# A change to a kernel

A Trainium2 kernel in raw Bass. Each change is traced through the code before it is run; then its result is given, and at the end why.

## The inputs

From the reference program:

~~~python
kernel_name = 'mk_seq_preln_d1_jaxref_r8_961147'
_drawn_inputs = setup_inputs
def setup_inputs(seed: int=0):
    np.random.seed(seed)
    _w = jnp.asarray
    def _L0_attn_setup():
        import jax, jax.numpy as jnp
        import numpy as np
        import math
        B, S, DM = (1, 256, 512)
        H, HKV, HD = (32, 8, 128)
        EPS = 1e-06
        NEG_INF = -1e+30
        def _alibi_slopes(n_heads: int) -> np.ndarray:
            start = 2 ** (-2 ** (-(math.log2(n_heads) - 3)))
            return np.array([start * start ** i for i in range(n_heads)], dtype=np.float32)
        def _rmsnorm(t, w):
            tf = t.astype(jnp.float32)
            inv = jax.lax.rsqrt(jnp.mean(tf * tf, axis=-1, keepdims=True) + EPS)
            return (tf * inv * w).astype(t.dtype)
        key = jax.random.key(seed)
        ks = jax.random.split(key, 5)
        std = 0.02
        return {'x': jax.random.normal(ks[0], (B, S, DM), dtype=jnp.float32), 'Wq': jax.random.normal(ks[1], (H * HD, DM), dtype=jnp.float32) * std, 'Wk': jax.random.normal(ks[2], (HKV * HD, DM), dtype=jnp.float32) * std, 'Wv': jax.random.normal(ks[3], (HKV * HD, DM), dtype=jnp.float32) * std, 'Wo': jax.random.normal(ks[4], (H * HD, DM), dtype=jnp.float32).T * (std / math.sqrt(2 * 32)), 'q_norm_w': jnp.ones((HD,), dtype=jnp.float32), 'k_norm_w': jnp.ones((HD,), dtype=jnp.float32)}
    _L0_attn_in = _L0_attn_setup()
    def _L0_ffn_setup():
        import jax, jax.numpy as jnp
        import numpy as np
        ALPHA = 32
        R = 16
        SCALING = ALPHA / R
        key = jax.random.key(seed)
        k1, k2, k3, k4 = jax.random.split(key, 4)
        B_, S, D = (4, 256, 512)
        H, r, O = (8, R, 512)
        x = jax.random.normal(k1, (B_, S, D), dtype=jnp.float32)
        A = jax.random.normal(k2, (H, r, D), dtype=jnp.float32) * 0.02
        Bm = jax.random.normal(k3, (H, O, r), dtype=jnp.float32) * 0.02
        Wr = jax.random.normal(k4, (H, D), dtype=jnp.float32) * 0.02
        br = jnp.zeros((H,), dtype=jnp.float32)
        return {'x': x, 'A': A, 'B': Bm, 'Wr': Wr, 'br': br}
    _L0_ffn_in = _L0_ffn_setup()
    _d = {'L0_attn_x': _L0_attn_in['x'], 'L0_attn_Wq': _L0_attn_in['Wq'], 'L0_attn_Wk': _L0_attn_in['Wk'], 'L0_attn_Wv': _L0_attn_in['Wv'], 'L0_attn_Wo': _L0_attn_in['Wo'], 'L0_attn_q_norm_w': _L0_attn_in['q_norm_w'], 'L0_attn_k_norm_w': _L0_attn_in['k_norm_w'], 'L0_ffn_A': _L0_ffn_in['A'], 'L0_ffn_B': _L0_ffn_in['B'], 'L0_ffn_Wr': _L0_ffn_in['Wr'], 'L0_ffn_br': _L0_ffn_in['br']}
    _x0 = _d['L0_attn_x']
    _d['L0_attn_x'] = jax.random.normal(jax.random.fold_in(jax.random.key(seed), 1), (2, 1024, 512), dtype=_x0.dtype)
    del _x0
    return _d
def setup_inputs(seed=0):
    import zlib
    import numpy as np
    out = dict(_drawn_inputs(seed))
    spreads = {'L0_attn_q_norm_w': (1.0, 0.6), 'L0_attn_k_norm_w': (1.0, 0.6), 'L0_ffn_br': (0.0, 0.1)}
    factors = {'L0_attn_Wq': 3.269, 'L0_attn_Wk': 3.268}
    for name, (base, spread) in spreads.items():
        noise = np.random.default_rng([zlib.crc32(name.encode()), seed]).standard_normal(out[name].shape)
        drawn = base * np.exp(spread * noise) if base else spread * noise
        out[name] = jnp.asarray(drawn.astype(out[name].dtype))
    for name, factor in factors.items():
        out[name] = (out[name] * factor).astype(out[name].dtype)
    return out
~~~

## The kernel

This version passes the check below. Parts that the changes do not touch are left out, as marked.

~~~python
import itertools
import math
from contextlib import ExitStack
import numpy as np
import concourse.bass as bass
from concourse import mybir
ALU = mybir.AluOpType
ACT = mybir.ActivationFunctionType
F32 = mybir.dt.float32
F32R = mybir.dt.float32r
P = 128
LN_EPS = 1e-5
# ... lines 13 to 19 left out
def attention_lora_block(nc, x, Wq, Wk, Wv, Wo, q_norm_w, k_norm_w, A, B, Wr, br, out):
    NB, S, DM = x.shape
    HD = q_norm_w.shape[0]
    H = Wq.shape[0] // HD
    NG = Wk.shape[0] // HD
    G = H // NG
    NE, RK, _ = A.shape
    NT = S // P
    C = DM // P
# ... lines 29 to 32 left out
    RING = 3
    LAG = RING - 1
    def q_parts(s):
        return [("q_part", s, c) for c in range(C)] + [("square_q", s)]
    def step(s, following):
        more_q = range(1, NT + 2 if following else NT)
        n = s
        turn = [("turn", "p", s - 1, j) for j in range(n)]
        value = [("values", s - 1, j) for j in range(n)]
        middle = [[turn[j + LAG], value[j]] for j in range(n - LAG)]
        last = value[max(0, n - LAG):]
        m = len(middle)
        cuts = [0, (m + 2) // 3, (2 * m + 2) // 3, m]
        part = [sum(middle[cuts[i]:cuts[i + 1]], []) for i in range(3)]
        weights = [[], [], [], []]
        if s == 0:
            weights = [[("turn", "wo", 0), ("turn", "wo", 1)], [("turn", "wo", 2)], [("turn", "wo", 3)], []]
        if following and NT - 4 <= s < NT - 2:
            weights[1] = [("turn", "wkv", s - (NT - 4))]
        if following and s == NT - 2:
            weights = [[("turn", "wq", 0)], [("turn", "wq", 1)], [("turn", "wq", 2), ("turn", "wq", 3)], []]
        plan = [("scores", s, 0)]
        plan += [("y", s - 2)] if s >= 2 else []
        plan += weights[0] + [("exp", s, 0)] + turn[:1]
        plan += [("scores", s, 1)] + turn[1:LAG] + part[0][:2] + [("exp", s, 1)] + weights[1] + part[0][2:]
        plan += [("scores", s, 2), ("invert", s, 0)] + part[1][:2] + weights[2] + [("exp", s, 2)]
        plan += [("normalise", s, 0), ("normalise", s, 1)] + part[1][2:]
        plan += [("norm_q", s + 1)] if s + 1 in more_q else []
        plan += [("scores", s, 3)] + part[2][:2] + weights[3] + [("exp", s, 3)] + part[2][2:]
        plan += [("turn", "q", s + 1)] if s + 1 in more_q else []
        q = q_parts(s + 2) if s + 2 in more_q and s + 2 < NT + 2 - (s == NT - 1) else []
        plan += q[:1] + last[:-1] + q[1:2] + [("invert", s, 1), ("normalise", s, 2), ("normalise", s, 3)] + last[-1:]
        return plan + q[2:] + ([("inv_q", s + 2)] if q else [])
    def tail(following):
        n, s = NT, NT - 1
        turn = [("turn", "p", s, j) for j in range(n)]
        value = [("values", s, j) for j in range(n)]
        pair = [[turn[j + LAG], value[j]] for j in range(n - LAG)]
        if not following:
            return [("y", NT - 2)] + turn[:LAG] + sum(pair, []) + value[n - LAG:] + [("y", NT - 1)]
        plan = [("kv", 0), ("y", NT - 2)] + turn[:LAG] + [("kv", 1)] + pair[0] + pair[1] + [("kv", 2)]
        plan += pair[2] + [("kv", 3), ("inv_k",)] + pair[3] + [("table", 0)] + pair[4] + pair[5]
        plan += value[n - 2:] + [("norm_k",)] + q_parts(NT + 1)[:2] + [("split_v",)] + q_parts(NT + 1)[2:]
        return plan + [("inv_q", NT + 1), ("turn", "k", 0), ("turn", "k", 1), ("table", 1), ("y", NT - 1), ("table", 2), ("table", 3)]
    PREPARE = ([("turn", "wkv", i) for i in range(C // 2)] + [("turn", "wq", c) for c in range(C)]
               + [("table", 0)] + [("kv", i) for i in range(NT // 2)] + [("inv_k",)] + q_parts(NT) + [("inv_q", NT)]
# ... lines 79 to 85 stand in the diff
            UNIT_X[i], n = n, n + 1
        if 0 <= i - 3 < NT:
            UNIT_LOW[i - 3], n = n, n + 1
    def signals(kind):
        return tuple(sum(x[0] == kind for x in plan) for plan in (PREPARE, GROUP, LAST_GROUP))
    q_counts = tuple(sum(x[0] == "q_part" and x[2] == C - 1 for x in plan) for plan in (PREPARE, GROUP, LAST_GROUP))
    COUNTS = {
        "turned": (3, NT, *signals("turn"), 2 * NT),
        "hi_done": (0, NT, *signals("turn"), 0),
        "lo_done": (3, NT, *signals("turn"), 2 * NT),
        "ln_stats": (0, NT, 0, 0, 0, NT), "ln_moments": (0, NT, 0, 0, 0, NT), "ln_var_eps": (0, 2, 0, 0, 0, 2),
        "ln_rstd": (0, 2, 0, 0, 0, 2), "xn_ready": (0, NT, 0, 0, 0, NT),
# ... lines 98 to 114 left out
    def batch_at(name, b):
        pro, ln, prep, grp, last, ffn = COUNTS[name]
# ... lines 117 to 121 left out
    def group_at(name, b, g):
        pro, ln, prep, grp, last, ffn = COUNTS[name]
        return batch_at(name, b) + g * grp + (ln + prep)
    def ffn_at(name, b):
        pro, ln, prep, grp, last, ffn = COUNTS[name]
        return batch_at(name, b) + (ln + prep + (NG - 1) * grp + last)
# ... lines 128 to 131 left out
    def follow(work, plan):
        for kind, *what in plan:
            if kind in work:
                work[kind](*what)
    with ExitStack() as ctx:
        def sb(name, shape, dt=F32):
# ... lines 138 to 140 left out
        def sem(name):
            return ctx.enter_context(nc.semaphore(name))
# ... lines 143 to 159 left out
        bias = sb("bias", [P, G, S])
# ... lines 161 to 166 left out
        oT_hi = sb("oT_hi", [P, G, P], F32R)
        oT_lo = sb("oT_lo", [P, G, P], F32R)
        arT = sb("arT", [P, C, P + NE])
        bT = sb("bT", [P, DM])
# ... lines 171 to 176 left out
        wq_norm = sb("wq_norm", [P, 1])
        wk_norm = sb("wk_norm", [P, 1])
        wk_scaled = sb("wk_scaled", [P, 1])
        br_row = sb("br_row", [P, NE])
        stats = sb("stats", [P, NT, 6])
        moments = sb("moments", [P, NT, 2])
        var_eps = sb("var_eps", [P, NT])
        rstd = sb("rstd", [P, NT])
# ... lines 185 to 193 left out
        f_neg_max = sb("f_neg_max", [P, NT])
        f_sum = sb("f_sum", [P, NT])
        f_inv_t = sb("f_inv_t", [P, NT])
        slots = probs[:].rearrange("p a h s -> p (a h) s")
        kv_raw = probs[:, 0, 0:2, :].rearrange("p a (t d) -> p (a t) d", d=2 * HD)
        k_norm = probs[:, 0, 2, :].rearrange("p (t d) -> p t d", d=HD)
        x_normed = slots[:, :, 0:DM]
# ... lines 201 to 209 stand in the diff
        turn_ps = [psum(f"turn_ps{i}", [P, 512]) for i in range(RING)]
        q_ps = psum("q_ps", [P, 512])
        o_ps = psum("o_ps", [P, 512])
        y_ps = psum("y_ps", [P, 512])
        sems = {name: sem(name) for name in COUNTS}
        ident_ready = sem("ident_ready")
        rel_ready = sem("rel_ready")
        tables_ready = sem("tables_ready")
        wk_scaled_ready = sem("wk_scaled_ready")
# ... lines 219 to 225 stand in the diff
        stored = sem("stored")
        block = ctx.enter_context(nc.Block())
        def run_plans(engine, run, b, with_group=False):
            def prepared(name):
                return prepare_at(name, b) + (COUNTS[name][2] - COUNTS[name][3])
            run(PREPARE, prepared, lambda name: prepare_at(name, b), *([0] if with_group else []))
            with engine.Fori(0, NG - 1) as g:
                run(GROUP, lambda name: group_at(name, b, g), lambda name: group_at(name, b, g),
                    *([g + 1] if with_group else []))
            run(LAST_GROUP, lambda name: group_at(name, b, NG - 1), lambda name: group_at(name, b, NG - 1),
                *([NG - 1] if with_group else []))
        @block.sync
        def _(sp):
            x_v = x.rearrange("b (t p) d -> b p t d", p=P)
            out_v = out.rearrange("b (t p) d -> b p t d", p=P)
# ... lines 241 to 244 left out
            def load_wqkv(g):
                sp.dma_start(wkv_raw[:, 0, :], wk_v[g]).then_inc(wkv_loaded, 16)
                sp.dma_start(wkv_raw[:, 1, :], wv_v[g]).then_inc(wkv_loaded, 16)
                sp.dma_start(wq_raw[:], wq_v[g]).then_inc(wq_loaded, 16)
            def load_wo(g):
                sp.dma_start(wo_raw[:], wo_v[g]).then_inc(wo_loaded, 16)
            wo_turned = units(GROUP)["wo", G - 1] + 1
            def load_next(b, g, following):
                sp.wait_ge(sems["turned"], group_at("turned", b, g))
# ... lines 254 to 267 stand in the diff
                with sp.Fori(0, NG - 1) as g:
# ... lines 269 to 287 stand in the diff
                act.wait_ge(sems["turned"], base + unit + 1)
                if scale is None:
                    nc.scalar.activation(target, source, ACT.Copy).then_inc(sems["hi_done"], 1)
                else:
                    nc.scalar.activation(target, source, ACT.Copy, scale=scale).then_inc(sems["hi_done"], 1)
            with act.Fori(0, NB) as b:
                base = ln_at("turned", b)
                for t in range(NT):
                    high(base, t, xnT_hi[:, :, t * P:(t + 1) * P],
                         turn_ps[t % RING][:].rearrange("p (c n) -> p c n", c=C))
                def run(plan, at, start):
                    unit_of = units(plan)
                    base = start("turned")
                    def turn(what, *which):
                        unit = unit_of[(what, *which)]
                        bank = turn_ps[unit % RING][:]
                        if what == "p":
                            high(base, unit, pT_hi[:, piece(*which) % RING, :], bank)
                        elif what == "q":
                            high(base, unit, qT_hi[:, which[0] % 2].rearrange("p h n -> p (h n)"), bank, wq_norm[:])
                        elif what == "k":
                            high(base, unit, kT_hi[:, which[0] * 512:(which[0] + 1) * 512], bank, wk_scaled[:])
                        elif what == "wkv":
                            i = which[0]
                            high(base, unit, wkvT_hi[:, 2 * i:2 * i + 2, :].rearrange("p c n -> p (c n)"), bank)
                        elif what == "wq":
                            high(base, unit, wqT_hi[:, which[0], :], bank)
                        elif what == "wo":
                            high(base, unit, woT_hi[:, which[0], :], bank)
                    def exp(s, h):
                        n = s * G + h
                        L = (s + 1) * P
                        act.wait_ge(sems["s_max"], at("s_max") + n + 1)
# ... lines 321 to 323 left out
                    def square_q(s):
                        act.wait_ge(sems["q_full"], at("q_full") + s - 1)
                        for h in range(G):
                            last = nc.scalar.activation(qn[:, h, :], q_ps[:, h * HD:(h + 1) * HD], ACT.Square,
                                                        accum_out=q_sum[:, h:h + 1])
                        last.then_inc(sems["q_squares"], 1)
                    def kv(i):
                        act.wait_ge(sems["kv_full"], start("kv_full") + i + 1)
                        for t in range(2):
                            last = nc.scalar.activation(k_norm[:, 2 * i + t, :], s_ps[:, 512 * (i % 2) + t * 2 * HD:][:, 0:HD],
                                                        ACT.Square, accum_out=k_sum[:, 2 * i + t:2 * i + t + 1])
                        last.then_inc(sems["kv_squares"], 1)
                    def split_v():
                        act.wait_ge(sems["kv_copied"], start("kv_copied") + NT // 2)
# ... lines 338 to 350 stand in the diff
                    nc.scalar.activation(f_weights[:, t, :], f_logits[:, t, :], ACT.Exp, bias=f_neg_max[:, t:t + 1],
                                         scale=-1.0, accum_out=f_sum[:, t:t + 1]).then_inc(sems["f_exp"], 1)
        @block.gpsimd
        def _(pool):
            nc.gpsimd.memset(ident[:], 0.0).then_inc(pool_step, 1)
            nc.gpsimd.iota(rel[:], [[1, S]], base=-(S - P), channel_multiplier=-1,
                           allow_small_or_imprecise_dtypes=True).then_inc(pool_step, 1)
# ... lines 358 to 364 left out
            def inverse_root(base_eps, target, eps_t, source, eps, n, name_eps, name_out):
                nc.gpsimd.tensor_tensor(eps_t, source, eps, ALU.add).then_inc(sems[name_eps], 1)
                pool.wait_ge(sems[name_eps], base_eps + 1)
                nc.gpsimd.tensor_tensor(target, eps_t, minus_half[:, 0:n], ALU.pow).then_inc(sems[name_out], 1)
            def layer_norm(at):
                half = NT // 2
                for i in range(2):
                    r = slice(i * half, (i + 1) * half)
                    pool.wait_ge(sems["ln_moments"], at("ln_moments") + half * (i + 1))
                    inverse_root(at("ln_var_eps") + i, rstd[:, r], var_eps[:, r], moments[:, r, 1], ln_eps[:], half,
                                 "ln_var_eps", "ln_rstd")
            with pool.Fori(0, NB) as b:
                layer_norm(lambda name: ln_at(name, b))
                def run(plan, at, start, g):
                    def inv_q(s):
                        n = at("q_sum_eps") + s - 2
                        pool.wait_ge(sems["q_squares"], at("q_squares") + s - 1)
                        inverse_root(n, q_inv_t[:], q_sum_eps_t[:], q_sum[:], rms_eps[:, 0:G], G, "q_sum_eps", "q_inv")
                    def inv_k():
# ... lines 384 to 386 left out
                    def normalise(s, h):
                        L = (s + 1) * P
                        if h % 2 == 0:
                            pool.wait_ge(sems["p_inv"], at("p_inv") + 2 * s + h // 2 + 1)
                        row = probs[:, s % 2, h, 0:L]
                        nc.gpsimd.tensor_tensor(row, row, p_inv_t[:, s % 2, h:h + 1].to_broadcast((P, L)),
                                                ALU.mult).then_inc(sems["p_ready"], 1)
                    def table(h):
                        if h == 0:
                            pool.wait_ge(sems["turned"], start("turned") + 1)
                        if plan is GROUP:
                            pool.wait_ge(sems["s_max"], at("s_max") + (NT - 1) * G + h + 1)
                        nc.gpsimd.tensor_tensor(bias[:, h, :], rel[:],
                                                slope_row[:, bass.ds(g * G + h, 1)].to_broadcast((P, S)),
                                                ALU.mult).then_inc(sems["bias_ready"], 1)
                    follow({"inv_q": inv_q, "inv_k": inv_k, "normalise": normalise, "table": table}, plan)
                run_plans(pool, run, b, True)
                layer_norm(lambda name: ffn_at(name, b))
        @block.vector
        def _(dve):
# ... lines 407 to 409 left out
            for h in range(H):
                last = nc.vector.memset(slope_row[:, h:h + 1], float(slopes[h]))
            last.then_inc(tables_ready, 1)
            dve.wait_ge(small_loaded, 48)
            carriers = itertools.count()
            def alone():
# ... lines 416 to 442 stand in the diff
                    nc.vector.tensor_tensor(target, source, high.bitcast(F32), ALU.subtract).then_inc(sems["lo_done"], 1)
                else:
                    nc.vector.scalar_tensor_tensor(target, source, scale, high.bitcast(F32), ALU.mult,
# ... lines 446 to 453 stand in the diff
                    cols = slice(t * P, (t + 1) * P)
                    low(base, t, xnT_lo[:, :, cols], turn_ps[t % RING][:].rearrange("p (c n) -> p c n", c=C),
                        xnT_hi[:, :, cols])
                def run(plan, at, start):
                    unit_of = units(plan)
                    base = start("hi_done")
                    def turn(what, *which):
                        unit = unit_of[(what, *which)]
                        bank = turn_ps[unit % RING][:]
                        if what == "p":
                            r = piece(*which) % RING
                            low(base, unit, pT_lo[:, r, :], bank, pT_hi[:, r, :])
                        elif what == "q":
                            flat = "p h n -> p (h n)"
                            low(base, unit, qT_lo[:, which[0] % 2].rearrange(flat), bank, qT_hi[:, which[0] % 2].rearrange(flat),
                                wq_norm[:])
                        elif what == "k":
                            cols = slice(which[0] * 512, (which[0] + 1) * 512)
                            low(base, unit, kT_lo[:, cols], bank, kT_hi[:, cols], wk_scaled[:])
                        elif what == "wkv":
                            chunks = slice(2 * which[0], 2 * which[0] + 2)
                            low(base, unit, wkvT_lo[:, chunks, :].rearrange("p c n -> p (c n)"), bank,
                                wkvT_hi[:, chunks, :].rearrange("p c n -> p (c n)"))
                        elif what == "wq":
# ... lines 478 to 484 stand in the diff
                            dve.wait_ge(sems["bias_ready"], at("bias_ready") - G + h + 1)
                        dve.wait_ge(sems["s_full"], at("s_full") + n + 1)
                        alone()
                        at_col = 512 * (h % 2) if L <= 512 else 0
                        nc.vector.tensor_tensor_reduce(
                            out=probs[:, s % 2, h, 0:L], in0=s_ps[:, at_col:at_col + L], in1=bias[:, h, S - L:S],
                            scale=-1.0, scalar=BIG, op0=ALU.add, op1=ALU.min,
                            accum_out=neg_max[:, s % 2, h:h + 1]).then_inc(sems["s_max"], 1)
                    def invert(s, i):
                        n = s * G + 2 * i + 1
                        dve.wait_ge(sems["p_exp"], at("p_exp") + n + 1)
                        nc.vector.reciprocal(p_inv_t[:, s % 2, 2 * i:2 * i + 2],
                                             p_sum[:, s % 2, 2 * i:2 * i + 2]).then_inc(sems["p_inv"], 1)
                    def norm_q(s):
                        dve.wait_ge(sems["q_inv"], at("q_inv") + s - 1)
                        nc.vector.tensor_tensor(qn[:], q_ps[:].rearrange("p (h d) -> p h d", h=G),
                                                q_inv_t[:].unsqueeze(2).to_broadcast((P, G, HD)),
                                                ALU.mult).then_inc(sems["q_normed"], 1)
                    def kv(i):
# ... lines 504 to 507 left out
                    def norm_k():
                        dve.wait_ge(sems["kv_copied"], start("kv_copied") + NT // 2)
                        dve.wait_ge(sems["k_inv"], start("k_inv") + 1)
                        nc.vector.tensor_tensor(k_norm[:], kv_raw[:, :, 0:HD],
                                                k_inv_t[:].unsqueeze(2).to_broadcast((P, NT, HD)),
                                                ALU.mult).then_inc(sems["k_normed"], 1)
                    def split_v():
# ... lines 515 to 531 stand in the diff
                def y_ready(t):
                    if t == 0:
                        dve.wait_ge(sems["y_added"], fat("y_added"))
                layer_norm(fat, y_ready)
                for i in range(NT + 4):
                    if i < NT:
                        dve.wait_ge(sems["turned"], fat("turned") + UNIT_X[i] + 1)
                        nc.vector.tensor_copy(x_turned[:, i, :], turn_ps[UNIT_X[i] % RING][:]).then_inc(sems["lo_done"], 1)
# ... lines 540 to 546 left out
                    if 0 <= i - 2 < NT:
# ... lines 548 to 551 left out
                        nc.vector.tensor_scalar(f_gates[:, t, :], f_weights[:, t, :], f_inv_t[:, t:t + 1],
                                                NE * LORA_SCALING, ALU.mult, ALU.mult).then_inc(sems["f_gate"], 1)
                        dve.wait_ge(sems["f_gate"], fat("f_gate") + t + 1)
                        nc.vector.tensor_tensor(low_gated[:, t, :].rearrange("p (h r) -> p h r", r=RK),
                                                (q_ps, o_ps)[t % 2][:, 0:P].rearrange("p (h r) -> p h r", r=RK),
                                                f_gates[:, t, :].unsqueeze(2).to_broadcast((P, NE, RK)),
                                                ALU.mult).then_inc(sems["f_low"], 1)
                    if 0 <= i - 3 < NT:
                        t = i - 3
                        dve.wait_ge(sems["turned"], fat("turned") + UNIT_LOW[t] + 1)
                        nc.vector.tensor_copy(low_turned[:, t, :], turn_ps[UNIT_LOW[t] % RING][:, 0:P]).then_inc(sems["lo_done"], 1)
                    if 0 <= i - 4 < NT:
                        t = i - 4
                        dve.wait_ge(sems["f_out"], fat("f_out") + t + 1)
                        nc.vector.tensor_tensor(y[:, t, :], y_ps[:], y[:, t, :], ALU.add).then_inc(sems["f_added"], 1)
        @block.tensor
        def _(pe):
# ... lines 569 to 577 stand in the diff
                for i, ((a_hi, a_lo), (b_hi, b_lo)) in enumerate(pairs):
                    for k, (a, m) in enumerate(((a_hi, b_hi), (a_hi, b_lo), (a_lo, b_hi))):
                        last = nc.tensor.matmul(target, a, m, start=start and i == 0 and k == 0,
# ... lines 581 to 590 stand in the diff
                    pe.wait_ge(sems["xn_ready"], ln_at("xn_ready", b) + t + 1)
                    turn(base, t, [x_normed[:, t, c * P:(c + 1) * P] for c in range(C)])
                def run(plan, at, start, g):
                    unit_of = units(plan)
                    base = start("lo_done")
                    ready = b * NG + g + 1
                    def turn_what(what, *which):
                        unit = unit_of[(what, *which)]
                        if what == "p":
                            s, j = which
                            if j == 0:
                                pe.wait_ge(sems["p_ready"], at("p_ready") + (s + 1) * G)
                            sources = [probs[:, s % 2, h, j * P:(j + 1) * P] for h in range(G)]
                        elif what == "q":
                            pe.wait_ge(sems["q_normed"], at("q_normed") + which[0])
                            sources = [qn[:, h, :] for h in range(G)]
                        elif what == "k":
                            if which[0] == 0:
                                pe.wait_ge(sems["k_normed"], start("k_normed") + 1)
                            sources = [k_norm[:, t, :] for t in range(4 * which[0], 4 * which[0] + 4)]
                        elif what == "wkv":
                            if which[0] == 0:
                                pe.wait_ge(wkv_loaded, 32 * ready)
                            sources = [wkv_raw[:, m, c * P:(c + 1) * P]
                                       for c in (2 * which[0], 2 * which[0] + 1) for m in range(2)]
                        elif what == "wq":
                            if which[0] == 0:
                                pe.wait_ge(wq_loaded, 16 * ready)
                            sources = [wq_raw[:, h, which[0] * P:(which[0] + 1) * P] for h in range(G)]
                        elif what == "wo":
                            if which[0] == 0:
                                pe.wait_ge(wo_loaded, 16 * (ready if plan is LAST_GROUP else ready - 1))
                            sources = [wo_raw[:, c, which[0] * P:(which[0] + 1) * P] for c in range(C)]
                        turn(base, unit, sources)
                    def q_part(s, c):
                        if c == 0:
                            if plan is PREPARE and s == NT:
                                pe.wait_ge(sems["lo_done"], base + unit_of["wq", C - 1] + 1)
                            elif plan is GROUP and s == NT:
                                pe.wait_ge(sems["lo_done"], base + unit_of["wq", C - 1] + 1)
                            if not (plan is PREPARE and s == NT):
                                pe.wait_ge(sems["q_normed"], at("q_normed") + s - 1)
                        tok = slice(s % NT * P, (s % NT + 1) * P)
                        last = split_product(q_ps[:], [((xnT_hi[:, c, tok], xnT_lo[:, c, tok]), (wqT_hi[:, c, :], wqT_lo[:, c, :]))],
                                             start=c == 0, stop=c == C - 1)
                        if c == C - 1:
                            last.then_inc(sems["q_full"], 1)
                    def scores(s, h):
                        L = (s + 1) * P
                        n = s * G + h
                        if h == 0 and s == 0:
                            pe.wait_ge(sems["lo_done"], base)
                        elif h == 0:
                            pe.wait_ge(sems["lo_done"], base + unit_of["q", s] + 1)
                        if L > 512:
                            pe.wait_ge(sems["s_max"], at("s_max") + n)
                        elif n >= 2:
                            pe.wait_ge(sems["s_max"], at("s_max") + n - 1)
                        for c in range(0, L, 512):
                            w = min(512, L - c)
                            at_col = 512 * (h % 2) if L <= 512 else c
                            last = split_product(s_ps[:, at_col:at_col + w],
                                                 [((qT_hi[:, s % 2, h, :], qT_lo[:, s % 2, h, :]),
                                                   (kT_hi[:, c:c + w], kT_lo[:, c:c + w]))])
                        last.then_inc(sems["s_full"], 1)
                    def kv(i):
                        if i == 0 and plan is PREPARE:
                            pe.wait_ge(sems["lo_done"], base + unit_of["wkv", C // 2 - 1] + 1)
                        elif i == 0:
                            pe.wait_ge(sems["s_max"], at("s_max") + NT * G)
                        if i >= 2:
                            pe.wait_ge(sems["kv_copied"], start("kv_copied") + i - 1)
                        for t in range(2):
                            tok = slice((2 * i + t) * P, (2 * i + t + 1) * P)
                            col = 512 * (i % 2) + t * 2 * HD
                            last = split_product(s_ps[:, col:col + 2 * HD],
                                                 [((xnT_hi[:, c, tok], xnT_lo[:, c, tok]), (wkvT_hi[:, c, :], wkvT_lo[:, c, :]))
                                                  for c in range(C)])
                        last.then_inc(sems["kv_full"], 1)
                    def values(s, j):
                        if s == 0:
                            pe.wait_ge(sems["v_lo_done"], at("v_lo_done"))
                        r = piece(s, j) % RING
                        pe.wait_ge(sems["lo_done"], base + unit_of["p", s, j] + 1)
                        last = split_product(o_ps[:], [((v_hi[:, j, :], v_lo[:, j, :]), (pT_hi[:, r, :], pT_lo[:, r, :]))],
                                             start=j == 0, stop=j == s)
                        if j == s:
                            last.then_inc(sems["o_full"], 1)
                    def y_product(s):
                        pe.wait_ge(sems["o_lo"], at("o_lo") + s + 1)
                        if s == 0:
                            pe.wait_ge(sems["lo_done"], base + unit_of["wo", G - 1] + 1)
                        else:
                            pe.wait_ge(sems["y_added"], at("y_added") + s)
# ... lines 685 to 691 left out
                for i in range(NT + 4):
                    if i < NT:
                        pe.wait_ge(sems["xn_ready"], fat("xn_ready") + i + 1)
                        turn(fat("lo_done"), UNIT_X[i], [x_normed[:, i, c * P:(c + 1) * P] for c in range(C)])
                    if 0 <= i - 1 < NT:
                        t = i - 1
                        pe.wait_ge(sems["lo_done"], fat("lo_done") + UNIT_X[t] + 1)
                        if t >= 2:
                            pe.wait_ge(sems["f_low"], fat("f_low") + t - 1)
                        for c in range(C):
                            last = nc.tensor.matmul((q_ps, o_ps)[t % 2][:, 0:P + NE], x_turned[:, t, c * P:(c + 1) * P],
                                                    arT[:, c, :], start=c == 0, stop=c == C - 1)
                        last.then_inc(sems["f_full"], 1)
# ... lines 705 to 708 left out
                    if 0 <= i - 4 < NT:
                        t = i - 4
                        pe.wait_ge(sems["lo_done"], fat("lo_done") + UNIT_LOW[t] + 1)
                        if t:
                            pe.wait_ge(sems["f_added"], fat("f_added") + t)
                        nc.tensor.matmul(y_ps[:], low_turned[:, t, :], bT[:], start=True, stop=True).then_inc(sems["f_out"], 1)
_INS = ["L0_attn_x", "L0_attn_Wq", "L0_attn_Wk", "L0_attn_Wv", "L0_attn_Wo", "L0_attn_q_norm_w", "L0_attn_k_norm_w",
        "L0_ffn_A", "L0_ffn_B", "L0_ffn_Wr", "L0_ffn_br"]
def kernel(**inputs):
# ... lines 718 to 721 left out
    for name in _INS:
        a = np.ascontiguousarray(inputs[name])
        arrays[f"in_{name}"] = a
        args.append(nc.dram_tensor(f"in_{name}", a.shape, mybir.dt.from_np(a.dtype), kind="ExternalInput").ap())
    shape = inputs["L0_attn_x"].shape
    args.append(nc.dram_tensor("out_0", shape, F32, kind="ExternalOutput").ap())
    attention_lora_block(nc, *args)
    return run_bass_kernel_spmd(nc, [arrays], core_ids=[0]).results[0]["out_0"]
~~~

## The check

Each version is built for the chip and then run in the instruction-level simulator with its race detector on. The run must end, and the outputs must be finite and agree with the reference within bounds. A version can fail by a data race, a semaphore race, a deadlock, NaN or inf, wrong values, a read of memory that it has not written, or a refusal by the build. The simulator fills memory that was never written with NaN and refuses most reads of bytes that still belong to an earlier tile.

## Change 1, to the kernel above

~~~diff
--- before.py
+++ after.py
@@ -79,7 +79,18 @@
                + [("norm_k",), ("turn", "k", 0), ("turn", "k", 1), ("split_v",), ("norm_q", NT), ("turn", "q", NT)]
                + q_parts(NT + 1) + [("inv_q", NT + 1)] + [("table", h) for h in range(1, G)])
     GROUP = sum((step(s, True) for s in range(NT)), []) + tail(True)
-    LAST_GROUP = sum((step(s, False) for s in range(NT)), []) + tail(False)
+    split = []
+    for x_ in GROUP:
+        split.append(x_)
+        if x_[0] == "scores": split.append(("max", *x_[1:]))
+        if x_[0] == "values" and x_[1] == x_[2]: split.append(("split_o", x_[1]))
+        if x_[0] == "y": split.append(("add_y", x_[1]))
+    GROUP = split
+    def own(kind, *which):
+        return not (kind in ("kv", "inv_k", "norm_k", "split_v", "table") or kind == "turn" and which[0] in ("wkv", "wq", "k")
+                    or kind in ("q_part", "square_q", "inv_q", "norm_q") and which[0] >= NT
+                    or kind == "turn" and which[0] == "q" and which[1] >= NT)
+    LAST_GROUP = [x for x in GROUP if own(*x)]
     UNIT_X, UNIT_LOW, n = {}, {}, 0
     for i in range(NT + 3):
         if i < NT:
@@ -201,9 +212,10 @@
         x_turned = slots[:, :, DM:2 * DM]
         low_gated = bias[:, 0, :].rearrange("p (t n) -> p t n", n=P)
         low_turned = bias[:, 1, :].rearrange("p (t n) -> p t n", n=P)
-        a_raw = slots[:, 0, 0:DM]
-        wr_raw = slots[0:NE, 1, 0:DM]
-        b_raw = slots[:, 2, 0:DM].rearrange("p (o h r) -> p o h r", o=C, r=RK)
+        a_raw = bias[:, 0, 0:DM]
+        wr_raw = bias[0:NE, 1, 0:DM]
+        b_raw = bias[:, 2, 0:DM].rearrange("p (h o r) -> p h o r", o=C, r=RK)
+        b_sorted = bias[:, 3, 0:DM].rearrange("p (o h r) -> p o h r", o=C, r=RK)
         f_logits, f_weights, f_gates = (
             bias[:, 2, i * NT * NE:(i + 1) * NT * NE].rearrange("p (t n) -> p t n", n=NE) for i in range(3))
         s_ps = psum("s_ps", [P, 1024])
@@ -219,7 +231,8 @@
         pool_step = sem("pool_step")
         small_loaded = sem("small_loaded")
         ffn_loaded = sem("ffn_loaded")
-        x_loaded = [sem(f"x_loaded{i}") for i in range(NT // 2)]
+        b_sorted_ready = sem("b_sorted_ready")
+        x_loaded = [sem(f"x_loaded{i}") for i in range(NT)]
         wkv_loaded = sem("wkv_loaded")
         wq_loaded = sem("wq_loaded")
         wo_loaded = sem("wo_loaded")
@@ -254,14 +267,10 @@
                 load_wqkv(following)
                 sp.wait_ge(sems["turned"], group_at("turned", b, g) + wo_turned)
                 load_wo(following)
-            def load_x(b):
-                for i in range(NT // 2):
-                    sp.dma_start(y[:, 2 * i:2 * i + 2, :], x_v[b, :, 2 * i:2 * i + 2, :]).then_inc(x_loaded[i], 16)
-            def store(b):
-                for t in range(NT):
-                    sp.wait_ge(sems["f_added"], ffn_at("f_added", b) + t + 1)
-                    sp.dma_start(out_v[b, :, t, :], y[:, t, :]).then_inc(stored, 16)
-            load_x(0)
+            def load_x(b, t):
+                sp.dma_start(y[:, t, :], x_v[b, :, t, :]).then_inc(x_loaded[t], 16)
+            for t in range(NT):
+                load_x(0, t)
             load_wqkv(0)
             load_wo(0)
             for b in range(NB):
@@ -269,19 +278,33 @@
                     load_next(b, g, g + 1)
                 if b < NB - 1:
                     load_next(b, NG - 1, 0)
-                store(b)
-                sp.wait_ge(stored, 16 * NT * (b + 1))
-                if b < NB - 1:
-                    load_x(b + 1)
+                for t in range(NT + 1):
+                    if t < NT:
+                        sp.wait_ge(sems["f_added"], ffn_at("f_added", b) + t + 1)
+                        sp.dma_start(out_v[b, :, t, :], y[:, t, :]).then_inc(stored, 16)
+                    if t:
+                        sp.wait_ge(stored, 16 * (NT * b + t))
+                        if b < NB - 1:
+                            load_x(b + 1, t - 1)
         @block.scalar
         def _(act):
+            act.dma_start(wk_norm[:], k_norm_w.rearrange("(p a) -> p a", a=1)).then_inc(small_loaded, 16)
+            act.dma_start(wq_norm[:], q_norm_w.rearrange("(p a) -> p a", a=1)).then_inc(small_loaded, 16)
+            act.dma_start(br_row[:], br.rearrange("(a n) -> a n", a=1).broadcast_to((P, NE))).then_inc(small_loaded, 16)
             act.dma_start(a_raw, A.rearrange("h r d -> (h r) d")).then_inc(ffn_loaded, 16)
             act.dma_start(wr_raw, Wr).then_inc(ffn_loaded, 16)
-            for o in range(C):
-                act.dma_start(b_raw[:, o], B.rearrange("h (o p) r -> o p h r", p=P)[o]).then_inc(ffn_loaded, 16)
-            act.dma_start(wq_norm[:], q_norm_w.rearrange("(p a) -> p a", a=1)).then_inc(small_loaded, 16)
-            act.dma_start(wk_norm[:], k_norm_w.rearrange("(p a) -> p a", a=1)).then_inc(small_loaded, 16)
-            act.dma_start(br_row[:], br.rearrange("(a n) -> a n", a=1).broadcast_to((P, NE))).then_inc(small_loaded, 16)
+            act.dma_start(b_raw, B.rearrange("h (p o) r -> p h o r", o=C)).then_inc(ffn_loaded, 16)
+            act.wait_ge(ffn_loaded, 48)
+            nc.scalar.activation(b_sorted.rearrange("p o h r -> p h o r"), b_raw, ACT.Copy).then_inc(b_sorted_ready, 1)
+            act.wait_ge(sems["turned"], 1)
+            nc.scalar.activation(arT[:, :, 0:P], turn_ps[0][:].rearrange("p (c n) -> p c n", c=C),
+                                 ACT.Copy).then_inc(sems["lo_done"], 1)
+            act.wait_ge(sems["turned"], 2)
+            nc.scalar.activation(arT[:, :, P:P + NE], turn_ps[1][:, 0:C * NE].rearrange("p (c n) -> p c n", c=C),
+                                 ACT.Copy).then_inc(sems["lo_done"], 1)
+            act.wait_ge(sems["turned"], 3)
+            nc.scalar.activation(bT[:].rearrange("p (n o) -> p o n", o=C), turn_ps[2][:].rearrange("p (o n) -> p o n", o=C),
+                                 ACT.Copy).then_inc(sems["lo_done"], 1)
             act.wait_ge(small_loaded, 48)
             act.wait_ge(wk_scaled_ready, 1)
             def high(base, unit, target, source, scale=None):
@@ -338,13 +361,12 @@
                         if plan is GROUP:
                             act.wait_ge(sems["o_full"], at("o_full") + NT)
                         nc.scalar.activation(v_hi[:], kv_raw[:, :, HD:2 * HD], ACT.Copy).then_inc(sems["v_hi_done"], 1)
-                    def values(s, j):
-                        if j == s:
-                            act.wait_ge(sems["o_full"], at("o_full") + s + 1)
-                            nc.scalar.activation(oT_hi[:].rearrange("p h n -> p (h n)"), o_ps[:],
-                                                 ACT.Copy).then_inc(sems["o_hi"], 1)
+                    def split_o(s):
+                        act.wait_ge(sems["o_full"], at("o_full") + s + 1)
+                        nc.scalar.activation(oT_hi[:].rearrange("p h n -> p (h n)"), o_ps[:],
+                                             ACT.Copy).then_inc(sems["o_hi"], 1)
                     follow({"turn": turn, "exp": exp, "square_q": square_q, "kv": kv, "split_v": split_v,
-                            "values": values}, plan)
+                            "split_o": split_o}, plan)
                 run_plans(act, run, b)
                 for t in range(NT):
                     act.wait_ge(sems["f_max"], ffn_at("f_max", b) + t + 1)
@@ -416,27 +438,29 @@
                 nc.vector.memset(scratch[:, next(carriers) % CARRIERS, :], 0.0)
             nc.vector.tensor_scalar(wk_scaled[:], wk_norm[:], math.sqrt(HD), None, ALU.mult).then_inc(wk_scaled_ready, 1)
             dve.wait_ge(wk_scaled_ready, 1)
-            dve.wait_ge(sems["turned"], 1)
-            nc.vector.tensor_copy(arT[:, :, 0:P], turn_ps[0][:].rearrange("p (c n) -> p c n", c=C)).then_inc(sems["lo_done"], 1)
-            dve.wait_ge(sems["turned"], 2)
-            nc.vector.tensor_copy(arT[:, :, P:P + NE], turn_ps[1][:, 0:C * NE].rearrange("p (c n) -> p c n", c=C)).then_inc(sems["lo_done"], 1)
-            dve.wait_ge(sems["turned"], 3)
-            nc.vector.tensor_copy(bT[:], turn_ps[2][:]).then_inc(sems["lo_done"], 1)
             def layer_norm(at, ready):
                 half = NT // 2
-                for i in range(2):
-                    for t in range(i * half, (i + 1) * half):
+                def statistics(tiles):
+                    for t in tiles:
                         ready(t)
                         nc.vector.bn_stats(stats[:, t, :], y[:, t, :]).then_inc(sems["ln_stats"], 1)
-                    for t in range(i * half, (i + 1) * half):
+                def mean_variance(tiles):
+                    for t in tiles:
                         dve.wait_ge(sems["ln_stats"], at("ln_stats") + t + 1)
                         alone()
                         nc.vector.bn_aggr(moments[:, t, :], stats[:, t, :]).then_inc(sems["ln_moments"], 1)
-                for t in range(NT):
-                    if t % half == 0:
-                        dve.wait_ge(sems["ln_rstd"], at("ln_rstd") + t // half + 1)
-                    nc.vector.tensor_scalar(x_normed[:, t, :], y[:, t, :], moments[:, t, 0:1], rstd[:, t:t + 1],
-                                            ALU.subtract, ALU.mult).then_inc(sems["xn_ready"], 1)
+                def normalise(tiles):
+                    dve.wait_ge(sems["ln_rstd"], at("ln_rstd") + tiles[0] // half + 1)
+                    for t in tiles:
+                        nc.vector.tensor_scalar(x_normed[:, t, :], y[:, t, :], moments[:, t, 0:1], rstd[:, t:t + 1],
+                                                ALU.subtract, ALU.mult).then_inc(sems["xn_ready"], 1)
+                first, second = range(half), range(half, NT)
+                statistics(first)
+                mean_variance(first)
+                statistics(second)
+                normalise(first)
+                mean_variance(second)
+                normalise(second)
             def low(base, unit, target, source, high, scale=None):
                 dve.wait_ge(sems["hi_done"], base + unit + 1)
                 if scale is None:
@@ -446,8 +470,7 @@
                                                    ALU.subtract).then_inc(sems["lo_done"], 1)
             with dve.Fori(0, NB) as b:
                 def x_ready(t):
-                    if t % 2 == 0:
-                        dve.wait_ge(x_loaded[t // 2], b * 16 + 16)
+                    dve.wait_ge(x_loaded[t], b * 16 + 16)
                 layer_norm(lambda name: ln_at(name, b), x_ready)
                 base = ln_at("hi_done", b)
                 for t in range(NT):
@@ -478,7 +501,7 @@
                             low(base, unit, wqT_lo[:, which[0], :], bank, wqT_hi[:, which[0], :])
                         elif what == "wo":
                             low(base, unit, woT_lo[:, which[0], :], bank, woT_hi[:, which[0], :])
-                    def scores(s, h):
+                    def score_max(s, h):
                         n = s * G + h
                         L = (s + 1) * P
                         if s == 0:
@@ -515,17 +538,16 @@
                         dve.wait_ge(sems["v_hi_done"], start("v_hi_done") + 1)
                         nc.vector.tensor_tensor(v_lo[:], kv_raw[:, :, HD:2 * HD], v_hi[:].bitcast(F32),
                                                 ALU.subtract).then_inc(sems["v_lo_done"], 1)
-                    def values(s, j):
-                        if j == s:
-                            dve.wait_ge(sems["o_hi"], at("o_hi") + s + 1)
-                            nc.vector.tensor_tensor(oT_lo[:].rearrange("p h n -> p (h n)"), o_ps[:],
-                                                    oT_hi[:].rearrange("p h n -> p (h n)").bitcast(F32),
-                                                    ALU.subtract).then_inc(sems["o_lo"], 1)
+                    def split_o(s):
+                        dve.wait_ge(sems["o_hi"], at("o_hi") + s + 1)
+                        nc.vector.tensor_tensor(oT_lo[:].rearrange("p h n -> p (h n)"), o_ps[:],
+                                                oT_hi[:].rearrange("p h n -> p (h n)").bitcast(F32),
+                                                ALU.subtract).then_inc(sems["o_lo"], 1)
                     def add_y(s):
                         dve.wait_ge(sems["y_full"], at("y_full") + s + 1)
                         nc.vector.tensor_tensor(y[:, s, :], y_ps[:], y[:, s, :], ALU.add).then_inc(sems["y_added"], 1)
-                    follow({"turn": turn, "scores": scores, "invert": invert, "norm_q": norm_q, "kv": kv, "norm_k": norm_k,
-                            "split_v": split_v, "values": values, "y": add_y}, plan)
+                    follow({"turn": turn, "max": score_max, "invert": invert, "norm_q": norm_q, "kv": kv, "norm_k": norm_k,
+                            "split_v": split_v, "split_o": split_o, "add_y": add_y}, plan)
                 run_plans(dve, run, b)
                 def fat(name):
                     return ffn_at(name, b)
@@ -569,9 +591,9 @@
             def turn(base, unit, sources, start_free=None):
                 if base is not None:
                     pe.wait_ge(sems["lo_done"], base + max(0, unit - RING + 1))
-                width = sources[0].shape[0]
+                width, rows = sources[0].shape[0], sources[0].shape[1]
                 for i, source in enumerate(sources):
-                    last = nc.tensor.transpose(turn_ps[unit % RING][0:source.shape[1], i * width:(i + 1) * width],
+                    last = nc.tensor.transpose(turn_ps[unit % RING][0:rows, i * width:(i + 1) * width],
                                                source, ident[0:width, 0:width])
                 last.then_inc(sems["turned"], 1)
             def split_product(target, pairs, start=True, stop=True):
@@ -581,10 +603,11 @@
                                                 stop=stop and i == len(pairs) - 1 and k == 2)
                 return last
             pe.wait_ge(ident_ready, 1)
-            pe.wait_ge(ffn_loaded, 16 * (2 + C))
+            pe.wait_ge(ffn_loaded, 48)
             turn(None, 0, [a_raw[:, c * P:(c + 1) * P] for c in range(C)])
             turn(None, 1, [wr_raw[:, c * P:(c + 1) * P] for c in range(C)])
-            turn(None, 2, [b_raw[:, o].rearrange("p h r -> p (h r)") for o in range(C)])
+            pe.wait_ge(b_sorted_ready, 1)
+            turn(None, 2, [b_sorted[:, o].rearrange("p h r -> p (h r)") for o in range(C)])
             with pe.Fori(0, NB) as b:
                 base = ln_at("lo_done", b)
                 for t in range(NT):
~~~

### Trace

**Step 1. The hunks in order.**
- Plans: `GROUP` gains `max`, `split_o`, `add_y` entries; `LAST_GROUP` becomes a filter of `GROUP`.
- Views: `a_raw`, `wr_raw`, `b_raw` move from `slots` (`probs`) to `bias`; `b_sorted` is new in `bias[:, 3]`.
- Semaphores: `b_sorted_ready` is new; `x_loaded` grows from NT/2 to NT.
- Sync: `load_x` works per tile; the stores and the next batch's loads are interleaved on `stored`.
- Scalar: small loads come first, B arrives in one DMA, a sorting copy is added, and three evacuations of `turn_ps[0..2]` into `arT` and `bT` raise `lo_done`.
- Scalar and Vector: `values` becomes `split_o`, `scores` becomes `max`, `y` becomes `add_y`.
- Vector: the three setup copies leave; `layer_norm` is reordered; `x_ready` waits per tile.
- Tensor: `rows` is hoisted, the `ffn_loaded` wait is 48, and a `b_sorted_ready` wait is added.

Shapes: S = 1024, NT = 8, DM = 512, C = 4, G = 4, NE = 8, NB = 2.

**Step 2. Is the filtered `LAST_GROUP` the old list?** For s = 6, `step(6, True)` adds the `wq` turns, `q_part`, `square_q` and `inv_q` for 8; all are removed, by `which[0] in ("wkv", "wq", "k")` or by `which[0] >= NT`. For s = 7, `norm_q` 8 and `turn q` 8 are removed, and no q parts exist since 9 < 9 fails. For s = 4 and 5 the `wkv` turns go. At s = 0 the four `wo` turns stay. The tail reduces to `y` 6, turns 0 and 1, the pairs, the last two values, `y` 7. That is the old order. The new entries follow their parent directly, and `follow` lets each engine take its own kinds, so Vector and Scalar keep their relative order. `PREPARE` has no scores, values or y, so it needs no split.

**Step 3. Who else touches `bias` during setup?** The DMAs write it first. PE reads slots 0 and 1 after `pe.wait_ge(ffn_loaded, 48)`, three DMAs of 16, the full total. Scalar reads `b_raw` after the same total. The first later writer is GpSimd's `table(0)`, behind `pool.wait_ge(sems["turned"], start("turned") + 1)`, which is past setup units 0 to 2; unit 2 itself waited on `b_sorted_ready`, so Scalar's read of `bias[:, 2]` is covered too. Tables 1 to 3 come later on that queue. `probs` now has no setup occupant, so the waits on `turned` removed from Vector no longer guard `x_normed`.

**Step 4. Is B still laid out correctly?** The load gives `b_raw[p, h, o, r] = B[h, 4p + o, r]`. The copy writes the same value to `b_sorted[p, o, h, r]`, over three free dimensions of 8, 4 and 16. The transpose leaves `turn_ps[2][hr, o*128 + p]`, and the last copy writes column 4p + o of `bT`. That is column d of the output. For Wr, width is 8 and rows 128, so 32 columns are filled and 32 read. Values are right, and the operands are SBUF or PSUM sources on Scalar with fp32 output to SBUF, which is legal.

**Step 5. Does `lo_done` with two incrementing engines stay ordered?** Scalar supplies counts 1, 2, 3. The first transpose of the batch is printed as `base + max(0, unit - RING + 1)`, with `pro` 3, so it waits for 3. Vector's first increment needs `hi_done`, which needs `turned` 4, which needs that transpose. All three Scalar increments therefore precede any Vector increment. The same wait protects banks 0 to 2 from being rewritten early. No cycle appears: Scalar's setup waits need DMA and PE only, PE needs `ident_ready`, DMA and Scalar's sort.

**Step 6. The `layer_norm` order.** `normalise(first)` waits for `ln_rstd` 1, which needs four moments; these were issued by `mean_variance(first)`. `normalise(second)` waits for 2 after moments 5 to 8. GpSimd reads columns 0 to 3 of `moments` while Vector writes `stats` 4 to 7, which are other bytes. In the FFN pass, tile 0's `y_added` wait still comes first, and it counts all the additions. In batch 1 all eight `x_loaded` waits come before the first `x_normed` write. This holds.

**Step 7. Does the store and reload loop on SP know which store has finished?** The lines are `sp.dma_start(out_v[b, :, t, :], y[:, t, :]).then_inc(stored, 16)`, then, if t, `sp.wait_ge(stored, 16 * (NT * b + t))`, then `load_x(b + 1, t - 1)`.

By hand, b = 0:
- t = 0: store 0 is issued; no wait.
- t = 1: `f_added` 2, store 1 is issued, then the wait for 16. Two stores are now outstanding and can supply up to 32. `load_x(1, 0)` then overwrites `y[:, 0, :]`.
- t = 4: stores 0 to 4 are issued and the wait is for 64 of a possible 80; the reload hits tile 3.
- t = 8: nothing is issued, and the wait for 128 is the full total.

At t = 1 the value 16 can be reached by, for example, 8 increments of store 0 and 8 of store 1. The Trainium skill's DMA page says each participating SDMA engine posts its own +1, the engines finish independently, and two in-flight DMAs sharing a semaphore can let a wait for the earlier one pass early; it calls for one semaphore per in-flight slot.

**Step 8. Does anything else order store 0 before the wait?** Both stores go out on SP with 128 partitions, so sixteen engines each. Within one engine, store 0's increment precedes store 1's, but nothing ties one engine to another. `f_added` 2 says that tile 1 is computed, and says nothing about store 0. The removed text waited once for `16 * NT * (b + 1)`, the whole total, before any reload. So the threshold at t = 1 to 7 is met by different sets of increments, and it does not show that the store that reads `y[:, t - 1, :]` has finished.

**Step 9. The new `x_loaded` semaphores.** Each has one DMA per batch; the batch 1 load of tile t follows store t, whose `f_added` follows Vector's earlier wait on it. `b * 16 + 16` is exact. Nothing further is found here.

**Step 10. Weighing.** The plans, the B layout, `lo_done` and the normalisation order close. What remains is `stored`: a partial count awaited while a later store is already outstanding on the same semaphore. The fault is in the wait itself, so a semaphore race is the first expected report. The doubt is whether the detector treats equal-shaped DMAs of one queue as finishing in order; the skill states that they do not.

Verdict before the run: it fails with a semaphore race (chance of passing: 22 in 100).

### Result

The version failed with a semaphore race.

~~~text
SemaphoreRace: SP (I-108) waits for semaphore $159 stored >= 16, which can be met by SP (I-104) (incremented it to 16) and also by SP (I-106) (incremented it to 32): on hardware the wait may pass after either.
~~~

## Trying a fix

Step 7 found this fault: the wait on $159 `stored` >= 16 at I-108 is its `t = 1` wait, I-104 being store 0 (to 16) and I-106 store 1 (to 32). Stores in flight together that are waited for one by one need separate semaphores; two suffice, because each iteration waits out the previous store.

~~~diff
--- before.py
+++ after.py
@@ -237,5 +237,5 @@
         wq_loaded = sem("wq_loaded")
         wo_loaded = sem("wo_loaded")
-        stored = sem("stored")
+        stored = [sem(f"stored{i}") for i in range(2)]
         block = ctx.enter_context(nc.Block())
         def run_plans(engine, run, b, with_group=False):
@@ -282,7 +282,7 @@
                     if t < NT:
                         sp.wait_ge(sems["f_added"], ffn_at("f_added", b) + t + 1)
-                        sp.dma_start(out_v[b, :, t, :], y[:, t, :]).then_inc(stored, 16)
+                        sp.dma_start(out_v[b, :, t, :], y[:, t, :]).then_inc(stored[t % 2], 16)
                     if t:
-                        sp.wait_ge(stored, 16 * (NT * b + t))
+                        sp.wait_ge(stored[(t - 1) % 2], 16 * (NT // 2 * b + (t - 1) // 2 + 1))
                         if b < NB - 1:
                             load_x(b + 1, t - 1)
~~~

Store t + 1 reuses the semaphore of store t - 1 only after SP has waited for store t - 1, so each awaited total has one source. Each parity gets four stores per batch: the last waits reach 64 in batch 0 and 128 in batch 1. The patch adds one semaphore. The remaining risk is a left-out use of `stored`, or a second fault in the moved setup or the reordered normalisation that the first report hid. Chance of passing: 86 in 100.

The patched version passed the check.

The pass confirms that the race on `stored` is gone and that no second fault shows under this check; the version was not run on a chip. The patch cures the fault: each parity has at most one store in flight when its total is awaited. Per-tile stores and reloads stay interleaved as the change intended.

## Why change 1 failed

An increment that a wait does not count, and that can help to meet it in place of one that it counts, is safe only when it is ordered after the wait or after the increments that the wait counted; the later store's increments were ordered after neither. The Trainium skill's DMA page gives the ground: the engines finish independently. Before the change, one wait per batch for `16 * NT * (b + 1)` stood with no later store outstanding.

Because the engines finish independently, the wait may pass early on a chip too: no semaphore then orders `load_x(b + 1, t - 1)` after store t - 1, which reads the same `y` tile. Whether data would be lost on a chip is not shown here.

The trace in hindsight. Steps 7 and 8 decided it, and their counts recount correctly. The doubt left in step 10, whether the detector takes equal DMAs of one queue as finishing in order, is settled for this wait: it does not order the increments of stores 0 and 1 on `stored`. Step 5 is wrong that Scalar's setup waits need DMA and PE only: `act.wait_ge(wk_scaled_ready, 1)` before the batch loop needs Vector. Vector raises it after its wait on `small_loaded`, and the patched version ran to its end, so this makes no cycle. Step 5 used the three increments in the `pro` field of `lo_done`; the body of `batch_at` is left out, so its base of 3 is likely, not shown.

To carry over. At each wait for at least a count, as when one final wait is split into per-transfer waits, check every increment that the wait does not count. If one is ordered neither after the wait nor after the increments that the wait counts, and can help to meet the wait in place of one of them, the threshold does not show that the awaited work has finished.
